# A change to a kernel

A Trainium2 kernel in raw Bass. Each change is traced through the code before it is run; then its result is given, and at the end why.

## The inputs

The reference program's inputs, by name, type and shape:

~~~text
x: float32 [128, 32, 128]
itok_B_0_8: int32 [128]
itok_B_0_2: int32 [128]
L0_cond_W1: float32 [10, 128, 32]
L0_cond_b1: float32 [10, 32]
L0_cond_W2: float32 [10, 32, 128]
L0_cond_b2: float32 [10, 128]
L0_cond_gamma: float32 [10, 128]
L0_cond_beta: float32 [10, 128]
L0_ffn_w_gate: float32 [512, 128]
L0_ffn_w_up: float32 [512, 128]
L0_ffn_w_down: float32 [128, 512]
L1_cond_wi: float32 [5, 128, 512]
L1_cond_wo: float32 [5, 512, 128]
L1_cond_swi: float32 [2, 128, 512]
L1_cond_swo: float32 [2, 512, 128]
L1_cond_g1: float32 [384, 128]
L1_cond_g2: float32 [128, 3]
L1_ffn_ln1_g: float32 [128]
L1_ffn_ln1_b: float32 [128]
L1_ffn_w_qkv: float32 [128, 384]
L1_ffn_b_qkv: float32 [384]
L1_ffn_w_o: float32 [128, 128]
L1_ffn_b_o: float32 [128]
L1_ffn_ln2_g: float32 [128]
L1_ffn_ln2_b: float32 [128]
L1_ffn_gate_w: float32 [128, 8]
L1_ffn_gate_b: float32 [8]
L1_ffn_W1: float32 [8, 128, 512]
L1_ffn_b1: float32 [8, 512]
L1_ffn_W2: float32 [8, 512, 128]
L1_ffn_b2: float32 [8, 128]
~~~

## The kernel

This version passes the check below. Parts that the changes do not touch are left out, as marked.

~~~python
from collections import namedtuple
from contextlib import ExitStack
import numpy as np
import concourse.bass as bass
from concourse import mybir
F32 = mybir.dt.float32
F32R = mybir.dt.float32r
BF16 = mybir.dt.bfloat16
I32 = mybir.dt.int32
ALU = mybir.AluOpType
ACT = mybir.ActivationFunctionType
AX = mybir.AxisListType.X
P = 128
B, S, D = 128, 32, 128
T = B * S
LANG, AD = 10, 32
LA = LANG * AD
INNER = 512
TYPES, NSH = 5, 2
H, DK = 16, 8
E = 8
FF = 512
KF = FF // P
SB = 4
NB = S // SB
W = SB * D
BT = P // S
TT = (B + TYPES * (BT - 1)) // BT
# ... lines 29 to 31 left out
XR = 12
# ... lines 33 to 38 left out
RW = D + 2
# ... lines 40 to 44 left out
B_WO = TYPES * KF
B_SWI = 2 * TYPES * KF
# ... lines 47 to 53 left out
HG = H // 4
# ... lines 55 to 61 stand in the diff
    ctx = ExitStack()
    def sb(name, shape, dt=F32, stack=None):
        return (stack or ctx).enter_context(nc.sbuf_tensor(name, shape, dt))
    def pb(name, shape, dt=F32, stack=None):
        return (stack or ctx).enter_context(nc.psum_tensor(name, shape, dt))
    def sem(name, stack=None):
        if name in kept:
            return kept[name]
# ... lines 70 to 80 stand in the diff
        x1t = sb("x1t", [P, S, D])
        ident = sb("ident", [P, P])
        tri = sb("tri", [P, P])
        ones = sb("ones", [P, P])
        hmask = sb("hmask", [P, HG])
        low_part = sb("low_part", [P, 1])
        type_slot = sb("type_slot", [P, S], I32)
        type_of_tile = sb("type_of_tile", [1, TT], I32)
# ... lines 89 to 91 left out
        x1_dram = nc.dram_tensor("x1_dram", (T, D), F32, kind="Internal").ap()
        xs_dram = nc.dram_tensor("xs_dram", (TT * P, D), F32, kind="Internal").ap()
        eo_dram = nc.dram_tensor("eo_dram", (TT * P, D), F32, kind="Internal").ap()
# ... lines 95 to 97 left out
        rowT = sb("p_rowT", [P, NT], I32)
        spread = sb("p_spread", [P, P])
        tile_of = sb("p_tile_of", [P, NT])
        none = sb("p_none", [P, RW])
        half = sb("p_half", [P, SB])
        vs = sb("p_vs", [P, SB, BT, HG + 1, GW])
        wgm = sb("p_wgm", [P, 3 * D])
        lng = sb("p_lng", [P, 1])
        lnb = sb("p_lnb", [P, 1])
        bcol = sb("p_bcol", [P, 2])
        bqk = sb("p_bqk", [P, 2])
        bkm = sb("p_bkm", [P, HG])
        bv = sb("p_bv", [P, D])
        quad = sb("p_quad", [P, BT])
        wo = sb("p_wo", [P, D])
        bo = sb("p_bo", [P, D])
        g1 = sb("p_g1", [P, 3, D])
        g2 = sb("p_g2", [P, 3])
        gT = sb("p_gT", [P, 3, B])
        gw = sb("p_gw", [P, E])
        gwm = sb("p_gwm", [P, E])
        gbias = sb("p_gbias", [P, E])
        gb2 = sb("p_gb2", [P, E])
        c = sb("p_c", [P, 2 * E + ET])
        wide = sb("p_wide", [P, E])
        base = sb("p_base", [P, E])
        trash = sb("p_trash", [P, XR])
        part = sb("p_part", [P, 1])
        idt = sb("p_idt", [P, 2, NT])
        trib = sb("p_trib", [P, P], BF16)
        oneb = sb("p_oneb", [P, P], BF16)
        run = sb("p_run", [P, E])
        b1, b2, ln2 = sb("b1", [E * KF, P]), sb("b2", [P, E * D]), sb("ln2", [P, 2])
        bT = sb("p_bT", [P, E * KF])
        cws = sb("cws", [P, NSH * KF, 2, D], F32R)
# ... lines 133 to 143 stand in the diff
                w1 = sb("w1a", [P, LA], stack=layer0)
                w2 = sb("w2a", [P, 3, D], stack=layer0)
                bias1 = sb("bias1", [P, LA], F32R, layer0)
                tab = sb("tab", [P, 3, D], F32R, layer0)
                lang1h = sb("lang1h", [P, B], F32R, layer0)
                gb = sb("gb", [P, 2, D], stack=layer0)
                wgq = sb("wgq", [P, INNER], BF16, layer0)
                wuq = sb("wuq", [P, INNER], BF16, layer0)
                wdq = sb("wdq", [P, KF, D], BF16, layer0)
                wsc = sb("wsc", [P, 4], stack=layer0)
                KT = [(0, P), (P, P), (2 * P, LA - 2 * P)]
                zero = sb("zero", [P, ZW], stack=layer0)
                x_loaded = [sem(f"x_loaded{q}") for q in range(NB)]
# ... lines 157 to 167 stand in the diff
        combine(nc, sb, sem, x1t, y_dram, out)
def carry(eng, signal):
    eng.wait_ge(signal, 1)
def after(eng, signal, value):
    if not (isinstance(value, int) and value <= 0):
        eng.wait_ge(signal, value)
def rolled(eng, step, tiles, unroll, drain, tail=1, head=1):
    for t in range(head * unroll):
        step(t // unroll, t, t % unroll)
    rounds = tiles // unroll
    with eng.Fori(head, rounds - tail) as n:
        for c in range(unroll):
            step(n, unroll * n + c, c)
    for t in range(tiles - tail * unroll, tiles + drain):
        step(t // unroll, t, t % unroll)
# ... lines 183 to 186 left out
def setup(nc, a, sb, pb, sem, x1, ident, tri, ones, hmask, low_part, type_slot, type_of_tile, xs_dram,
          w1, w2, bias1, tab, lang1h, gb, wgq, wuq, wdq, wsc, KT, zero, x_loaded, w_loaded, rows_cleared):
    with ExitStack() as st:
# ... lines 190 to 209 left out
        offs = sb("s_offs", [P, TYPES], stack=st)
# ... lines 211 to 223 left out
        cleared, diag, sums, means, tabs, ranks, ty1h, step, gbd = (
            sem("s_" + n, st) for n in
            ("cleared", "diag", "sums", "means", "tabs", "ranks", "ty1h", "step", "gbd"))
        C_I, C_T, C_1, C_H, C_M, C_P, C_S, C_J = np.cumsum([0, P, P, P, HG, 1, TYPES, S]).tolist()
        with nc.Block(no_gpsimd_drain=True) as block:
# ... lines 229 to 328 left out
            def _(pe):
                pe.wait_ge(ty1h, 1)
                nc.tensor.matmul(ps2[:, 0:TYPES], ones[:], t1h[:], start=True, stop=True)
                nc.tensor.matmul(ps3[:, 0:TYPES], tri[:], t1h[:], start=True, stop=True).then_inc(ranks, 1)
                pe.wait_ge(tabs, 1)
# ... lines 334 to 345 stand in the diff
        aT = sb("l_aT", [P, W], stack=st)
# ... lines 347 to 351 left out
        half = sb("l_half", [P, SB], stack=st)
# ... lines 353 to 373 left out
        turns = pb("l_turns", [P, SB, D], stack=st)
        pz = [pb(f"l_pz{n}", [P, W], stack=st) for n in range(2)]
        pa = pb("l_pa", [P, W], stack=st)
# ... lines 377 to 383 stand in the diff
        names = ("x_turned xT_made z_made hid_made a_made aT_made a_turned y_made stats mv_made ve_made rs_made "
                 "nm_made ng_made nrm_made amx_made sc_made qs_made xq_made xq_turned xqT_made g_prod u_prod g_made m_made "
                 "am_made sc2_made qs2_made mq_made m_turned mqT_made o_made x1_made parted halfed magic_made hid_padded").split()
        s_ = {n: sem("l_" + n, st) for n in names}
        (x_turned, xT_made, z_made, hid_made, a_made, aT_made, a_turned, y_made, stats, mv_made, ve_made, rs_made,
# ... lines 389 to 394 stand in the diff
            return 0 <= p < NP2
        with nc.Block(no_gpsimd_drain=True) as block:
            @block.tensor
            def _(pe):
# ... lines 399 to 463 left out
                def down(p):
                    pe.wait_ge(mqT_made, 2 * p + 2)
                    after(pe, x1_made, p)
                    for n in range(2):
                        for k in range(KF):
# ... lines 469 to 493 stand in the diff
                        down(2 * i - 1)
# ... lines 495 to 506 stand in the diff
                    act.wait_ge(x_turned, b + 1)
                    after(act, z_made, NK * (b - 1))
                    act.activation(xT[:, b % 2], turns[:].rearrange("p u d -> p (u d)"), ACT.Copy).then_inc(xT_made, 1)
# ... lines 510 to 529 left out
                def quantise(p):
# ... lines 531 to 536 left out
                    act.activation(sd[:, p % 2, :], sc2[:, p % 2, :], ACT.Identity, bias=zero[:, 0:1],
                                   scale=wsc[:, 3:4]).then_inc(sd_made, 1)
                def inner_turned(p):
                    for n, src in enumerate((pm, pa)):
                        act.wait_ge(m_turned, 2 * p + n + 1)
                        if n == 0:
                            after(act, o_made, p)
# ... lines 544 to 559 stand in the diff
                        inner_turned(2 * i - 1)
                    if block_ok(i):
# ... lines 562 to 564 left out
                    if block_ok(i + 3):
                        hidden(i + 3, 1)
# ... lines 567 to 577 stand in the diff
                def residual(b):
                    dve.wait_ge(a_turned, b + 1)
                    after(dve, nm_made, b - 1)
                    nc.vector.tensor_tensor(y[:, b % 2], turns[:], x1[:, b * SB:(b + 1) * SB, :], ALU.add).then_inc(y_made, 1)
# ... lines 582 to 624 left out
                def outer(p):
                    dve.wait_ge(o_made, p + 1)
                    dve.wait_ge(sd_made, p + 1)
                    for n in range(2):
# ... lines 629 to 656 stand in the diff
                    sp.wait_ge(x1_made, 2 * b + 2)
                    sp.dma_start(x1_dram.rearrange("(b s) d -> b s d", b=B)[:, b * SB:(b + 1) * SB, :],
                                 x1[:, b * SB:(b + 1) * SB, :]).then_inc(x1_stored, 16)
                sp.dma_start(raw[:], a["cw"][:, B_SWI:B_SWO, :]).then_inc(raw_loaded, 16)
                sp.dma_start(cwo[:], a["cw"][:, B_SWO:CB, :]).then_inc(wo_loaded, 16)
# ... lines 662 to 678 left out
            def _(pool):
# ... lines 680 to 697 left out
                def part(n):
                    c = slice(n * KF, (n + 1) * KF)
                    pool.wait_ge(raw_loaded, 16)
                    pool.tensor_copy(cws[:, c, 0], raw[:, c]).then_inc(parted, 1)
                    pool.wait_ge(parted, 2 * n + 1)
# ... lines 703 to 710 stand in the diff
                pool.memset(half[:], -0.5).then_inc(halfed, 1)
                pool.wait_ge(halfed, 1)
                pool.wait_ge(rows_cleared, 16)
                for i in range(FIRST, LAST + 1):
# ... lines 715 to 719 left out
                    if 0 <= i - FIRST < NSH:
                        part(i - FIRST)
# ... lines 722 to 746 stand in the diff
        h = sb("e_h", [P, 2, FF], stack=st)
        y = sb("e_y", [P, R, D], stack=st)
        pT = [pb(f"e_pT{q}", [P, 512], stack=st) for q in range(2)]
        pa = [pb(f"e_pa{q}", [P, 512], stack=st) for q in range(2)]
        pc = [pb(f"e_pc{q}", [P, 512], stack=st) for q in range(2)]
        py = [pb(f"e_py{q}", [P, 512], stack=st) for q in range(2)]
        loaded = [sem(f"e_loaded{q}", st) for q in range(U)]
        w_held = sem("e_w_held", st)
# ... lines 755 to 768 stand in the diff
                    if within(t + U, TT):
                        sp.wait_ge(x_turned, t + 1)
                        sp.dma_start(xs[:, c], xs_dram[bass.ds((t + U) * P, P), :]).then_inc(loaded[c], 16)
# ... lines 772 to 781 stand in the diff
            @block.gpsimd
            def _(pool):
                pool.memset(none[:], 0.0)
                pool.memset(half[:], -0.5).then_inc(halfed, 1)
                pool.wait_ge(halfed, 1)
                pool.memset(vs[:], 0.0).then_inc(ones_made, 1)
                pool.wait_ge(ones_made, 1)
                pool.tensor_copy(vs[:, :, :, HG, :].rearrange("p u b (g c) -> p (u b) g c", g=HG)[:, :, :, 0:HG],
                                 quad[:, None, None, :].to_broadcast([P, SB * BT, HG, HG]))
# ... lines 791 to 829 stand in the diff
                    return held[place]
# ... lines 831 to 846 left out
                def second(n, t, c, place):
# ... lines 848 to 850 left out
                    pe.wait_ge(a_made, t + 1)
                    pe.wait_ge(c_made, t + 1)
                    for k in range(KF):
                        last = nc.tensor.matmul(py[q][:, 0:D], h[:, q, k * P:(k + 1) * P],
# ... lines 855 to 864 stand in the diff
                    if within(t, TT):
                        first(n, t, c)
                    if within(t + 2, TT):
                        turn(*behind(n, t, c, -2, U))
# ... lines 869 to 879 stand in the diff
                    q = c % 2
                    act.wait_ge(x_turned, t + 1)
                    after(act, c_summed, t - 1)
                    act.activation(xT[:, q], pT[q][:, 0:P], ACT.Copy).then_inc(xT_made, 1)
                def hold(n, t, c):
# ... lines 885 to 887 left out
                    act.activation(to, w1[:, bass.ds(e * KF, KF), :], ACT.Copy).then_inc(w_held, 1)
                def hidden(n, t, c):
                    q = c % 2
# ... lines 891 to 898 stand in the diff
                def step(n, t, c):
                    if within(t + 2, TT):
                        hold(*behind(n, t, c, -2, U))
                    if within(t, TT):
                        hidden(n, t, c)
# ... lines 904 to 914 stand in the diff
                    q = c % 2
                    dve.wait_ge(c_summed, t + 1)
                    after(dve, y_summed, t - 1)
                    nc.vector.tensor_scalar(h[:, q, HF:FF], pc[q][:, 0:HF], 0.0, None, ALU.max).then_inc(c_made, 1)
                def result(n, t, c):
# ... lines 920 to 922 left out
                    nc.vector.tensor_copy(y[:, c % R], py[q][:, 0:D]).then_inc(y_made, 1)
                def step(n, t, c):
                    if within(t, TT):
# ... lines 926 to 982 stand in the diff
    VW = GW + DK
    HR = 4
    NH = NSH * KF
    KH = KF // 2
# ... lines 987 to 993 stand in the diff
        ew = sb("u_ew", [P, 2, SB, D], stack=st)
        mid = sb("u_mid", [P, SB, D], stack=st)
        xh = sb("u_xh", [P, 2, W], F32R, st)
        xl = sb("u_xl", [P, 2, W], F32R, st)
# ... lines 998 to 1026 left out
        gx, ge, wgt = (sb("u_" + n, [P, 3], stack=st) for n in ("gx", "ge", "wgt"))
# ... lines 1028 to 1031 left out
        both = sb("u_both", [P, SB, E], BF16, st)
# ... lines 1033 to 1061 left out
        pz = [pb(f"u_pz{n}", [P, W], stack=st) for n in range(2)]
        py = pb("u_py", [P, W], stack=st)
# ... lines 1064 to 1071 left out
        s_ = {n: sem("u_" + n, st) for n in names}
        (ew_made, x_turned, xh_made, xl_made, z_made, hh_made, s_made, mid_made,
         c_made, cb_made, stats1, mv1_made, ve1_made, rs1_made, nm_made, n_turned, nT_made, q_summed, k_summed,
         v_summed, qT_made, km_made, vtok_made, v_stored, vs_loaded, scored, mx_made, sub_made, p_made, p_turned,
         ptT_made, pv_made, ri_made, o_made, o_turned, oT_made, projected, x2_made, x1_added, stats2, mv2_made, ve2_made,
# ... lines 1077 to 1086 stand in the diff
        v_sent = [sem(f"v_sent{q}", st) for q in range(XR)]
        (v_held, v_turned, vxT_made, va_summed, vc_summed, va_made, vc_made, vy_summed, vbw_made, vto_made, vy_made, early_step,
         dealt) = (sem(n, st) for n in "v_held v_turned vxT_made va_summed vc_summed va_made vc_made vy_summed vbw_made vto_made "
                   "vy_made u_early_step u_dealt".split())
        C_W, C_O, C_T = 0, E, 2 * E
# ... lines 1092 to 1112 left out
        with nc.Block(no_gpsimd_drain=True) as block:
# ... lines 1114 to 1662 left out
            def _(act):
                def gate(i, n):
                    if i != -1:
                        return
                    if n == 0:
                        act.wait_ge(g_summed, 1)
                        act.activation(gT[:, 0], pe_[:, 0:B], ACT.Copy).then_inc(gT_made, 1)
                    elif n == 1:
                        act.wait_ge(g_first, 1)
# ... lines 1672 to 1678 stand in the diff
                    after(act, z_made, NH * (i - 1))
                    act.activation(xh[:, i % 2], pt_[:], ACT.Copy).then_inc(xh_made, 1)
# ... lines 1681 to 1745 left out
                def hidden_row(t):
                    act.wait_ge(va_summed, by_act(t))
                    after(act, vy_summed, t - 1)
                    z, ks = (pz[t % 2], range(KF)) if t < AT else (va(t), range(KH))
                    for k in ks:
# ... lines 1751 to 1757 stand in the diff
                        hidden(i, 0, 2)
# ... lines 1759 to 2423 left out
~~~

## The check

Each version is built for the chip and then run in the instruction-level simulator with its race detector on. The run must end, and the outputs must be finite and agree with the reference within bounds. A version can fail by a data race, a semaphore race, a deadlock, NaN or inf, wrong values, a read of memory that it has not written, or a refusal by the build. The simulator fills memory that was never written with NaN and refuses most reads of bytes that still belong to an earlier tile.

## Change 1, to the kernel above

~~~diff
--- before.py
+++ after.py
@@ -55,7 +55,7 @@
 GW = D // HG
 NT = T // P
 LO = 32
-Prepared = namedtuple("Prepared", """rowT spread tile_of none half vs x10 wraw wgm lng lnb bcol bqk bkm bvr bv
+Prepared = namedtuple("Prepared", """rowT spread tile_of none half vs wraw wgm lng lnb bcol bqk bkm bvr bv
                       quad wo bo g1 g2 gT gw gwm gbias gb2 c wide base trash part idt
                       trib oneb run trashi bT""")
 def adaln_ffn_moe_kernel(nc, a, out):
@@ -70,11 +70,10 @@
         handle = sems[-1].enter_context(nc.semaphore(name))
         numbers.append(handle.num)
         return handle
-    def reuse_semaphores():
-        nc.all_engine_barrier(sems_to_clear=range(min(numbers), max(numbers) + 1))
-        sems.pop().close()
+    def close_semaphores():
+        spent = range(min(numbers), max(numbers) + 1)
         sems.append(ctx.enter_context(ExitStack()))
-        numbers.clear()
+        return spent
     with ctx:
         kept = {"b_sent": ctx.enter_context(nc.semaphore("b_sent"))}
         sems, numbers = [ctx.enter_context(ExitStack())], []
@@ -133,11 +132,10 @@
         cwo = sb("cwo", [P, NSH * KF, D])
         with ExitStack() as cond:
             cwt = sb("cwt", [P, B_SWI, D], stack=cond)
-            x10 = sb("p_x10", [P, D], stack=cond)
             wraw = sb("p_wraw", [P, 3 * D], stack=cond)
             bvr = sb("p_bvr", [P, D], stack=cond)
             trashi = sb("p_trashi", [P, XR, TAG], I32, cond)
-            prep = Prepared(*(rowT, spread, tile_of, none, half, vs, x10, wraw, wgm, lng, lnb, bcol, bqk, bkm, bvr, bv, quad, wo,
+            prep = Prepared(*(rowT, spread, tile_of, none, half, vs, wraw, wgm, lng, lnb, bcol, bqk, bkm, bvr, bv, quad, wo,
                       bo, g1, g2, gT, gw, gwm, gbias, gb2, c, wide, base, trash, part, idt, trib, oneb, run, trashi, bT))
             with ExitStack() as layer0:
                 x1 = sb("x1", [P, S, D], stack=layer0)
@@ -157,11 +155,12 @@
                 w_loaded, rows_cleared = sem("w_loaded"), sem("rows_cleared")
                 setup(nc, a, sb, pb, sem, x1, ident, tri, ones, hmask, low_part, type_slot, type_of_tile, xs_dram,
                       w1, w2, bias1, tab, lang1h, gb, wgq, wuq, wdq, wsc, KT, zero, x_loaded, w_loaded, rows_cleared)
-                layer_zero(nc, a, sb, pb, sem, x1, ident, w1, w2, bias1, tab, lang1h, gb, KT, wgq, wuq, wdq, wsc,
+                layer_zero(nc, a, sb, pb, sem, x1, ident, ones, tri, hmask, low_part, w1, w2, bias1, tab, lang1h, gb, KT, wgq, wuq, wdq, wsc,
                            type_slot, xs_dram, x1_dram, rows_dram, zero, cwt, cws, cwo, b1, b2, ln2, prep, x_loaded, w_loaded, rows_cleared)
-            typed_experts(nc, sb, pb, sem, ident, ones, tri, hmask, low_part, type_slot, type_of_tile, x1_dram, x1t, xs_dram, eo_dram,
-                          cwt[:, 0:B_WO], cwt[:, B_WO:B_SWI], cws, cwo, b1, ln2, prep)
-        reuse_semaphores()
+            spent = close_semaphores()
+            typed_experts(nc, sb, pb, sem, ident, ones, type_of_tile, x1_dram, x1t, xs_dram, eo_dram,
+                          cwt[:, 0:B_WO], cwt[:, B_WO:B_SWI], prep, spent)
+        sems[0].close()
         biases = (b1, b2, ln2, sb("w2", [P, E * FF]), sb("w1", [P, E * FF]))
         layer_one(nc, a, sb, pb, sem, ident, ones, hmask, type_slot, x1t, eo_dram, v_dram, rows_dram, y_dram,
                   cws, cwo, prep, expert_of_tile, row_of_tile, row_low, row_high, biases)
@@ -334,12 +333,27 @@
                 nc.tensor.matmul(ps4[:, 0:2 * D], lang1h[:], tab[:, 0:2, :], start=True, stop=True).then_inc(gbd, 1)
                 pe.wait_ge(sums, 1)
                 nc.tensor.matmul(ps[:, 0:3], ones[:], tot[:], start=True, stop=True).then_inc(means, 1)
-def layer_zero(nc, a, sb, pb, sem, x1, ident, w1, w2, bias1, tab, lang1h, gb, KT, wgq, wuq, wdq, wsc,
+def layer_zero(nc, a, sb, pb, sem, x1, ident, ones, tri, hmask, low_part, w1, w2, bias1, tab, lang1h, gb, KT, wgq, wuq, wdq, wsc,
                type_slot, xs_dram, x1_dram, rows_dram, zero, cwt, cws, cwo, b1, b2, ln2, prep, x_loaded, w_loaded, rows_cleared):
     NK = len(KT)
     NP2 = S // 2
     FIRST, LAST = -4, NB
+    C_W, C_O, C_T = 0, E, 2 * E
     with ExitStack() as st:
+        (rowT, spread, tile_of, none, half_row, vs, wraw, wgm, lng, lnb, bcol, bqk, bkm, bvr, bv, quad, wo, bo, g1,
+         g2, gT, gw, gwm, gbias, gb2, c, wide, base, trash, part_of, idt, trib, oneb, run, trashi, bT) = prep
+        quarter = sb("l_quarter", [P, BT], stack=st)
+        gslot = sb("l_gslot", [P, NT], stack=st)
+        slotf = sb("l_slotf", [P, 1], stack=st)
+        lnb2 = sb("l_lnb2", [P, 2], stack=st)
+        lnbc = sb("l_lnbc", [P, P], stack=st)
+        perm = sb("l_perm", [P, P], stack=st)
+        bnat = sb("l_bnat", [P, 2], stack=st)
+        offs = sb("l_offs", [P, P], stack=st)
+        place = sb("l_place", [P, 2], stack=st)
+        xh = sb("l_xh", [P, B], F32R, st)
+        xl = sb("l_xl", [P, B], F32R, st)
+        gh = sb("l_gh", [P, NSH, FF], stack=st)
         slots_cleared = sem("slots_cleared", st)
         xT = sb("l_xT", [P, 2, W], stack=st)
         hid = sb("l_hid", [P, 2, 3, W], stack=st)
@@ -377,7 +391,8 @@
         pg = pb("l_pg", [P, INNER], stack=st)
         pu = pb("l_pu", [P, INNER], stack=st)
         pm = pb("l_pm", [P, INNER], stack=st)
-        po = pb("l_po", [P, 2, D], stack=st)
+        po = pb("l_po", [P, 2 + NSH, D], stack=st)
+        sums_bank = turns[:].rearrange("p u d -> p (u d)")
         raw_loaded = sem("l_raw_loaded", st)
         sent = sem("b_sent", st)
         x1_stored, wo_loaded = sem("l_x1_stored", st), sem("l_wo_loaded", st)
@@ -389,6 +404,11 @@
          nm_made, ng_made, nrm_made, amx_made, sc_made, qs_made, xq_made, xq_turned, xqT_made, g_prod, u_prod, g_made, m_made,
          am_made, sc2_made, qs2_made, mq_made, m_turned, mqT_made, o_made, x1_made, parted, halfed,
          magic_made, hid_padded) = (s_[n] for n in names)
+        once = ("part_made spread_made gslot_made g_turned g_high g_low rows_summed lnb_made offs_made b_summed bnat_made "
+                "b_turned b_made trash_made wide_made g_z gh_made g_summed").split()
+        o_ = {n: sem("l_" + n, st) for n in once}
+        (part_made, spread_made, gslot_made, g_turned, g_high, g_low, rows_summed, lnb_made, offs_made, b_summed, bnat_made,
+         b_turned, b_made, trash_made, wide_made, g_z, gh_made, g_summed) = (o_[n] for n in once)
         def block_ok(b):
             return 0 <= b < NB
         def pair_ok(p):
@@ -469,25 +489,70 @@
                             last = nc.tensor.matmul(po[:, n, :], mqT[:, n, k * P:(k + 1) * P], wdq[:, k, :],
                                                     start=(k == 0), stop=(k == KF - 1))
                     last.then_inc(o_made, 1)
+                def gate_turn():
+                    pe.wait_ge(x1_made, 1)
+                    pe.wait_ge(xqT_made, NB)
+                    nc.tensor.transpose(turns[:, 0, :], x1[:, 0, :], ident[:]).then_inc(g_turned, 1)
+                def gate_first(n):
+                    pe.wait_ge(g_low, 1)
+                    pe.wait_ge(parted, 2 * NSH)
+                    after(pe, gh_made, n)
+                    for k in range(KF):
+                        w = n * KF + k
+                        nc.tensor.matmul(turns[:, k, :], cws[:, w, 0], xh[:], start=True, stop=False)
+                        nc.tensor.matmul(turns[:, k, :], cws[:, w, 0], xl[:], start=False, stop=False)
+                        last = nc.tensor.matmul(turns[:, k, :], cws[:, w, 1], xh[:], start=False, stop=True)
+                    last.then_inc(g_z, 1)
+                def gate_second(n):
+                    pe.wait_ge(gh_made, n + 1)
+                    pe.wait_ge(wo_loaded, 16 * 20)
+                    for k in range(KF):
+                        last = nc.tensor.matmul(po[:, 2 + n, :], cwo[:, n * KF + k], gh[:, n, k * B:(k + 1) * B],
+                                                start=(k == 0), stop=(k == KF - 1))
+                    last.then_inc(g_summed, 1)
+                def sums_of_biases():
+                    pe.wait_ge(gh_made, NSH)
+                    pe.wait_ge(spread_made, 1)
+                    pe.wait_ge(gslot_made, 1)
+                    nc.tensor.matmul(sums_bank[:, D:D + NT], spread[:], gslot[:], start=True, stop=True).then_inc(rows_summed, 1)
+                    pe.wait_ge(lnb_made, 1)
+                    pe.wait_ge(offs_made, 1)
+                    nc.tensor.matmul(sums_bank[:, 2 * D:2 * D + 2], wraw[:, 0:D], lnb2[:], start=True, stop=True)
+                    nc.tensor.matmul(sums_bank[:, 2 * D + 2:2 * D + 4], wraw[:, D:2 * D], lnb2[:], start=True, stop=True)
+                    nc.tensor.matmul(sums_bank[:, 0:D], lnbc[:], wraw[:, 2 * D:3 * D], start=True, stop=True)
+                    nc.tensor.transpose(sums_bank[:, 3 * D:3 * D + E * KF], b1[:], ident[0:E * KF, 0:E * KF])
+                    nc.tensor.matmul(sums_bank[:, 2 * D + 4:2 * D + 4 + E], offs[:], gw[:], start=True, stop=True).then_inc(b_summed, 1)
+                def turn_bias():
+                    pe.wait_ge(bnat_made, 1)
+                    nc.tensor.matmul(sums_bank[:, 3 * D + E * KF:3 * D + E * KF + 2], perm[:], bnat[:], start=True, stop=True)\
+                        .then_inc(b_turned, 1)
                 pe.wait_ge(w_loaded, 16 * 4)
                 pe.wait_ge(hid_padded, 1)
                 for i in range(FIRST, LAST + 1):
                     if block_ok(i):
                         up(2 * i, 0)
+                    if i == NB - 1:
+                        gate_turn()
                     if block_ok(i + 2):
                         second(i + 2)
                     if block_ok(i):
                         up(2 * i, 1)
+                    if i == NB - 1:
+                        gate_first(0)
                     if block_ok(i + 2):
                         turn_back(i + 2)
                     if block_ok(i + 3):
                         first(i + 3, 0)
                     if pair_ok(2 * i - 1):
                         turn_inner(2 * i - 1)
+                    if i == NB:
+                        turn_bias()
                     if block_ok(i + 1):
                         turn_rows(i + 1)
                     if block_ok(i):
                         up(2 * i + 1, 0)
+                    if i == NB - 1:
+                        gate_first(1)
                     if block_ok(i + 3):
                         first(i + 3, 1)
                     if pair_ok(2 * i - 1):
@@ -495,12 +560,17 @@
                     if block_ok(i):
                         up(2 * i + 1, 1)
                         turn_inner(2 * i)
+                    if i == NB - 1:
+                        gate_second(0)
                     if block_ok(i + 3):
                         first(i + 3, 2)
                     if block_ok(i + 4):
                         turn_x(i + 4)
                     if block_ok(i):
                         down(2 * i)
+                    if i == NB - 1:
+                        gate_second(1)
+                        sums_of_biases()
             @block.scalar
             def _(act):
                 def turned(b):
@@ -544,16 +614,26 @@
                         act.activation(mqT[:, n, :], src[:], ACT.Copy, bias=-MAGIC).then_inc(mqT_made, 1)
                 act.dma_start(rows_dram.rearrange("(p a r) d -> p a (r d)", p=P, r=ZW // RW),
                               zero[:, None, :].to_broadcast([P, ROWS * RW // (P * ZW), ZW])).then_inc(slots_cleared, 16)
+                def gate_high():
+                    act.wait_ge(g_turned, 1)
+                    act.activation(xh[:], turns[:, 0, :], ACT.Copy).then_inc(g_high, 1)
+                def gate_hidden(n):
+                    act.wait_ge(g_z, n + 1)
+                    act.activation(gh[:, n], sums_bank, ACT.Relu).then_inc(gh_made, 1)
                 act.wait_ge(magic_made, 1)
                 for i in range(FIRST, LAST + 1):
                     if block_ok(i):
                         gate(2 * i, 0)
+                    if i == NB - 1:
+                        gate_high()
                     if block_ok(i + 2):
                         sums(i + 2)
                     if block_ok(i):
                         gate(2 * i, 1)
                     if pair_ok(2 * i - 1):
                         quantise(2 * i - 1)
+                    if i == NB - 1:
+                        gate_hidden(0)
                     if block_ok(i + 3):
                         hidden(i + 3, 0)
                     if pair_ok(2 * i - 1):
@@ -567,11 +647,16 @@
                     if block_ok(i):
                         gate(2 * i + 1, 1)
                         quantise(2 * i)
+                    if i == NB - 1:
+                        gate_hidden(1)
+                    if block_ok(i):
                         inner_turned(2 * i)
                     if block_ok(i + 3):
                         hidden(i + 3, 2)
                     if block_ok(i + 4):
                         turned(i + 4)
+                act.wait_ge(g_summed, NSH)
+                act.activation(gT[:, 1:3], po[:, 2:2 + NSH, :], ACT.Copy)
                 act.wait_ge(slots_cleared, 16)
             @block.vector
             def _(dve):
@@ -629,28 +714,95 @@
                         v = x1[:, 2 * p + n, :]
                         last = nc.vector.scalar_tensor_tensor(v, po[:, n, :], sd[:, p % 2, n:n + 1], v, ALU.mult, ALU.add)
                     last.then_inc(x1_made, 1)
+                def gate_low():
+                    dve.wait_ge(g_high, 1)
+                    nc.vector.tensor_tensor(xl[:], turns[:, 0, :], xh[:].bitcast(F32), ALU.subtract).then_inc(g_low, 1)
+                def spread_constants():
+                    dve.wait_ge(wo_loaded, 16 * 20)
+                    nc.vector.tensor_reduce(quarter[:], ident[:].rearrange("p (t k) -> p k t", k=BT), AX, ALU.add)\
+                        .then_inc(part_made, 1)
+                    nc.vector.tensor_reduce(tile_of[:], ident[:].rearrange("p (t k) -> p t k", k=BT), AX, ALU.add)
+                    nc.vector.tensor_copy(slotf[:], type_slot[:, 0:1]).then_inc(part_made, 1)
+                    nc.vector.tensor_copy(lnb2[:], lnb[:].to_broadcast([P, 2]))
+                    nc.vector.tensor_copy(lnbc[:], lnb[:].to_broadcast([P, P])).then_inc(lnb_made, 1)
+                    dve.wait_ge(part_made, 2)
+                    nc.vector.tensor_copy(spread[:].rearrange("p (k s) -> p k s", k=BT),
+                                          quarter[:, :, None].to_broadcast([P, BT, S])).then_inc(spread_made, 1)
+                    nc.vector.tensor_scalar(gslot[:], tile_of[:], slotf[:, 0:1], None, ALU.mult).then_inc(gslot_made, 1)
+                    nc.vector.tensor_copy(offs[:], ln2[:, 1:2].to_broadcast([P, P])).then_inc(offs_made, 1)
+                def weight_constants():
+                    for n in range(2):
+                        nc.vector.tensor_scalar(wgm[:, n * D:(n + 1) * D].rearrange("p (g j d) -> p j g d", g=HG, j=HG),
+                                                wraw[:, n * D:(n + 1) * D].rearrange("p (j g d) -> p j g d", g=HG, j=HG),
+                                                lng[:, 0:1], None, ALU.mult)
+                    nc.vector.tensor_scalar(wgm[:, 2 * D:3 * D], wraw[:, 2 * D:3 * D], lng[:, 0:1], None, ALU.mult)
+                    nc.vector.tensor_copy(perm[:].rearrange("p (g j d) -> p j g d", g=HG, j=HG),
+                                          ident[:].rearrange("p (j g d) -> p j g d", g=HG, j=HG))
+                    nc.vector.tensor_scalar(gwm[:], gw[:], ln2[:, 0:1], None, ALU.mult)
+                    nc.vector.tensor_copy(trib[:], tri[:])
+                    nc.vector.tensor_copy(oneb[:], ones[:])
+                def route_constants_made():
+                    nc.vector.tensor_copy(trash[:], trashi[:, :, 1]).then_inc(trash_made, 1)
+                    nc.vector.tensor_scalar(wide[:], c[:, C_W:C_O], -1.0, float(E), ALU.mult, ALU.add).then_inc(wide_made, 1)
+                    dve.wait_ge(trash_made, 1)
+                    nc.vector.tensor_scalar(part_of[:], trash[:, 0:1], -float(2 * T), None, ALU.add).then_inc(trash_made, 1)
+                    dve.wait_ge(wide_made, 1)
+                    nc.vector.tensor_scalar(base[:], wide[:], float(T + P), None, ALU.mult)
+                    nc.vector.tensor_scalar(run[:], wide[:], float(T + P), None, ALU.mult)
+                    dve.wait_ge(trash_made, 2)
+                    for k in range(2):
+                        nc.vector.tensor_scalar(place[:, k:k + 1], part_of[:], float(NT), float(k * T), ALU.mult, ALU.add).then_inc(trash_made, 1)
+                    dve.wait_ge(trash_made, 4)
+                    for k in range(2):
+                        nc.vector.tensor_scalar(idt[:, k], c[:, C_T:C_T + NT], 1.0 / P, place[:, k:k + 1], ALU.mult, ALU.add)
+                def sums_taken():
+                    dve.wait_ge(b_summed, 1)
+                    nc.vector.tensor_tensor(bnat[:], sums_bank[:, 2 * D:2 * D + 4].rearrange("p (w n) -> p w n", w=2)[:, :, 0],
+                                            bcol[:], ALU.add).then_inc(bnat_made, 1)
+                    dve.wait_ge(rows_summed, 1)
+                    nc.vector.tensor_scalar(rowT[:], sums_bank[:, D:D + NT], low_part[:, 0:1], None, ALU.add)
+                    nc.vector.tensor_copy(bT[:], sums_bank[:, 3 * D:3 * D + E * KF])
+                    nc.vector.tensor_tensor(bv[:], sums_bank[:, 0:D], bvr[:], ALU.add)
+                    nc.vector.tensor_tensor(gb2[:], sums_bank[:, 2 * D + 4:2 * D + 4 + E], gbias[:], ALU.add)
+                def bias_taken():
+                    dve.wait_ge(b_turned, 1)
+                    nc.vector.tensor_copy(bqk[:], sums_bank[:, 3 * D + E * KF:3 * D + E * KF + 2]).then_inc(b_made, 1)
+                    dve.wait_ge(b_made, 1)
+                    nc.vector.tensor_scalar(bkm[:], hmask[:], bqk[:, 1:2], None, ALU.mult)
                 nc.vector.memset(hid[KT[-1][1]:P, :, NK - 1, :], 0.0).then_inc(hid_padded, 1)
                 nc.vector.memset(magic[:], MAGIC).then_inc(magic_made, 1)
                 for i in range(FIRST, LAST + 1):
                     if block_ok(i):
                         inner(2 * i, 0)
+                    if i == NB - 1:
+                        gate_low()
                     if block_ok(i + 1):
                         rows(i + 1)
                     if block_ok(i + 2):
                         residual(i + 2)
+                    if i == NB - 1:
+                        route_constants_made()
                     if block_ok(i):
                         inner(2 * i, 1)
                     if block_ok(i + 2):
                         statistics(i + 2)
+                    if i == NB - 2:
+                        spread_constants()
                     if block_ok(i):
                         scales(2 * i)
                         inner(2 * i + 1, 0)
+                    if i == NB:
+                        bias_taken()
                     if pair_ok(2 * i - 1):
                         outer(2 * i - 1)
+                    if i == NB - 2:
+                        weight_constants()
                     if block_ok(i):
                         inner(2 * i + 1, 1)
                         scales(2 * i + 1)
                         outer(2 * i)
+                    if i == NB - 1:
+                        sums_taken()
             @block.sync
             def _(sp):
                 def store(b):
@@ -703,8 +855,6 @@
                     pool.tensor_tensor(cws[:, c, 1], raw[:, c], cws[:, c, 0].bitcast(F32), ALU.subtract).then_inc(parted, 1)
                 def scatter(p):
                     pool.wait_ge(x1_made, p + 1)
-                    if p == 0:
-                        pool.tensor_copy(prep.x10[:], x1[:, 0, :])
                     for s in (2 * p, 2 * p + 1):
                         pool.indirect_dma_start(xs_dram, bass.IndirectOffsetOnAxis(ap=type_slot[:, s:s + 1], axis=0),
                                                 x1[:, s, :], None).then_inc(sent, 16)
@@ -722,25 +872,12 @@
                     if pair_ok(2 * i - 1):
                         scatter(2 * i - 1)
                 pool.wait_ge(sent, 16 * S)
-def typed_experts(nc, sb, pb, sem, ident, ones, tri, hmask, low_part, type_slot, type_of_tile, x1_dram, x1t, xs_dram, eo_dram,
-                  w1, w2, cws, cwo, b1, gbc, prep):
+def typed_experts(nc, sb, pb, sem, ident, ones, type_of_tile, x1_dram, x1t, xs_dram, eo_dram, w1, w2, prep, spent):
     U, V, R = TILE_UNROLL, 3, 3
     HF = FF // 2
-    C_W, C_O, C_T = 0, E, 2 * E
     with ExitStack() as st:
-        (rowT, spread, tile_of, none, half, vs, x10, wraw, wgm, lng, lnb, bcol, bqk, bkm, bvr, bv, quad, wo, bo, g1,
-         g2, gT, gw, gwm, gbias, gb2, c, wide, base, trash, part, idt, trib, oneb, run, trashi, bT) = prep
-        quarter = sb("e_quarter", [P, BT], stack=st)
-        gslot = sb("e_gslot", [P, NT], stack=st)
-        slotf = sb("e_slotf", [P, 1], stack=st)
-        lnb2 = sb("e_lnb2", [P, 2], stack=st)
-        lnbc = sb("e_lnbc", [P, P], stack=st)
-        perm = sb("e_perm", [P, P], stack=st)
-        bnat = sb("e_bnat", [P, 2], stack=st)
-        offs = sb("e_offs", [P, P], stack=st)
-        place = sb("e_place", [P, 2], stack=st)
-        xh = sb("e_xh", [P, B], F32R, st)
-        xl = sb("e_xl", [P, B], F32R, st)
+        none, half, vs, quad = prep.none, prep.half, prep.vs, prep.quad
+        warm = sb("e_warm", [P, 1], stack=st)
         xs = sb("e_xs", [P, U, D], stack=st)
         held_w = sb("e_held_w", [P, V, FF], stack=st)
         xT = sb("e_xT", [P, 2, P], stack=st)
@@ -755,14 +892,11 @@
         stored = [sem(f"e_stored{q}", st) for q in range(R)]
         x_turned, xT_made, a_summed, c_summed, a_made, c_made, y_summed, y_made = (
             sem("e_" + n, st) for n in ("x_turned", "xT_made", "a_summed", "c_summed", "a_made", "c_made", "y_summed", "y_made"))
-        names = ("part_made spread_made gslot_made g_turned g_high g_low rows_summed lnb_made offs_made wg_made b_summed bnat_made "
-                 "b_turned b_made trash_made wide_made g_z gh_made g_summed halfed ones_made xt_loaded").split()
-        s_ = {n: sem("e_" + n, st) for n in names}
-        (part_made, spread_made, gslot_made, g_turned, g_high, g_low, rows_summed, lnb_made, offs_made, wg_made, b_summed, bnat_made,
-         b_turned, b_made, trash_made, wide_made, g_z, gh_made, g_summed, halfed, ones_made, xt_loaded) = (s_[n] for n in names)
+        halfed, ones_made, xt_loaded = (sem("e_" + n, st) for n in ("halfed", "ones_made", "xt_loaded"))
         with nc.Block(no_gpsimd_drain=True) as block:
             @block.sync
             def _(sp):
+                sp.sem_clear(spent)
                 for q in range(U):
                     sp.dma_start(xs[:, q], xs_dram[q * P:(q + 1) * P, :]).then_inc(loaded[q], 16)
                 def step(n, t, c):
@@ -772,10 +906,13 @@
                     if within(t - 2, TT):
                         sp.wait_ge(y_made, t - 1)
                         sp.dma_start(eo_dram[bass.ds((t - 2) * P, P), :], y[:, (c - 2) % R]).then_inc(stored[(c - 2) % R], 16)
-                for i in range(NB):
+                def load_rows(i):
                     sp.dma_start(x1t[:, i * SB:(i + 1) * SB, :], x1_dram[i * W:(i + 1) * W, :].rearrange("(u p) d -> p u d", p=P))\
                         .then_inc(xt_loaded, 16)
-                rolled(sp, step, TT, U, 2)
+                for t in range(TT + 2):
+                    step(t // U, t, t % U)
+                    if t % SB == SB - 1 and t // SB < NB:
+                        load_rows(t // SB)
                 sp.wait_ge(xt_loaded, 16 * NB)
                 for q in range(R):
                     sp.wait_ge(stored[q], 16 * (TT // R))
@@ -791,39 +928,6 @@
             @block.tensor
             def _(pe):
                 held = {}
-                def gate_first():
-                    pe.wait_ge(a_made, TT)
-                    pe.wait_ge(c_made, TT)
-                    pe.wait_ge(g_low, 1)
-                    for n, z in enumerate((pa[0], pc[0])):
-                        for k in range(KF):
-                            w, o = n * KF + k, z[:, k * B:(k + 1) * B]
-                            nc.tensor.matmul(o, cws[:, w, 0], xh[:], start=True, stop=False)
-                            nc.tensor.matmul(o, cws[:, w, 0], xl[:], start=False, stop=False)
-                            last = nc.tensor.matmul(o, cws[:, w, 1], xh[:], start=False, stop=True)
-                        last.then_inc(g_z, 1)
-                def gate_second(n):
-                    pe.wait_ge(gh_made, n + 1)
-                    for k in range(KF):
-                        last = nc.tensor.matmul(py[1][:, n * B:(n + 1) * B], cwo[:, n * KF + k], h[:, n, k * B:(k + 1) * B],
-                                                start=(k == 0), stop=(k == KF - 1))
-                    last.then_inc(g_summed, 1)
-                def sums_of_biases():
-                    pe.wait_ge(xT_made, TT)
-                    pe.wait_ge(spread_made, 1)
-                    pe.wait_ge(gslot_made, 1)
-                    nc.tensor.matmul(pT[0][:, 0:NT], spread[:], gslot[:], start=True, stop=True).then_inc(rows_summed, 1)
-                    pe.wait_ge(y_made, TT)
-                    pe.wait_ge(lnb_made, 1)
-                    pe.wait_ge(offs_made, 1)
-                    nc.tensor.matmul(py[0][:, 0:2], wraw[:, 0:D], lnb2[:], start=True, stop=True)
-                    nc.tensor.matmul(py[0][:, 2:4], wraw[:, D:2 * D], lnb2[:], start=True, stop=True)
-                    nc.tensor.matmul(py[0][:, D:2 * D], lnbc[:], wraw[:, 2 * D:3 * D], start=True, stop=True)
-                    nc.tensor.transpose(py[0][:, 3 * D:3 * D + E * KF], b1[:], ident[0:E * KF, 0:E * KF])
-                    nc.tensor.matmul(py[0][:, 2 * D:2 * D + E], offs[:], gw[:], start=True, stop=True).then_inc(b_summed, 1)
-                def turn_bias():
-                    pe.wait_ge(bnat_made, 1)
-                    nc.tensor.matmul(pT[1][:, 0:2], perm[:], bnat[:], start=True, stop=True).then_inc(b_turned, 1)
                 def weights_of(t, place):
                     if place not in held:
                         held[place] = pe.value_load(type_of_tile[0:1, bass.ds(t, 1)], min_val=0, max_val=TYPES - 1)
@@ -855,10 +959,8 @@
                                                 w2[:, bass.ds(e * KF + k, 1), :].rearrange("p o d -> p (o d)"),
                                                 start=(k == 0), stop=(k == KF - 1))
                     last.then_inc(y_summed, 1)
-                nc.tensor.transpose(py[0][:, 0:B], x10[:], ident[:]).then_inc(g_turned, 1)
                 turn(0, 0, 0)
                 turn(0, 1, 1)
-                pe.wait_ge(g_low, 1)
                 def step(n, t, c):
                     if c == 0:
                         held.clear()
@@ -869,11 +971,6 @@
                     if within(t - 1, TT):
                         second(*behind(n, t, c, 1, U), c - 1)
                 rolled(pe, step, TT, U, 1)
-                gate_first()
-                sums_of_biases()
-                gate_second(0)
-                turn_bias()
-                gate_second(1)
             @block.scalar
             def _(act):
                 def turned(n, t, c):
@@ -891,8 +988,7 @@
                     act.wait_ge(a_summed, t + 1)
                     after(act, y_summed, t - 1)
                     act.activation(h[:, q, 0:HF], pa[q][:, 0:HF], ACT.Relu).then_inc(a_made, 1)
-                act.wait_ge(g_turned, 1)
-                act.activation(xh[:], py[0][:, 0:B], ACT.Copy).then_inc(g_high, 1)
+                act.activation(warm[:], ones[:, 0:1], ACT.Exp)
                 for t in range(2):
                     hold(0, t, t)
                     turned(0, t, t)
@@ -904,11 +1000,6 @@
                     if within(t + 2, TT):
                         turned(*behind(n, t, c, -2, U))
                 rolled(act, step, TT, U, 0)
-                for n, z in enumerate((pa[0], pc[0])):
-                    act.wait_ge(g_z, n + 1)
-                    act.activation(h[:, n], z[:], ACT.Relu).then_inc(gh_made, 1)
-                act.wait_ge(g_summed, 2)
-                act.activation(gT[:, 1:3].rearrange("p j b -> p (j b)"), py[1][:, 0:2 * B], ACT.Copy)
             @block.vector
             def _(dve):
                 def hidden(n, t, c):
@@ -926,57 +1017,7 @@
                         hidden(n, t, c)
                     if within(t - 1, TT):
                         result(*behind(n, t, c, 1, U))
-                def constants_made():
-                    nc.vector.tensor_reduce(quarter[:], ident[:].rearrange("p (t k) -> p k t", k=BT), AX, ALU.add)\
-                        .then_inc(part_made, 1)
-                    nc.vector.tensor_reduce(tile_of[:], ident[:].rearrange("p (t k) -> p t k", k=BT), AX, ALU.add)
-                    nc.vector.tensor_copy(slotf[:], type_slot[:, 0:1]).then_inc(part_made, 1)
-                    nc.vector.tensor_copy(lnb2[:], lnb[:].to_broadcast([P, 2]))
-                    nc.vector.tensor_copy(lnbc[:], lnb[:].to_broadcast([P, P])).then_inc(lnb_made, 1)
-                    dve.wait_ge(part_made, 2)
-                    nc.vector.tensor_copy(spread[:].rearrange("p (k s) -> p k s", k=BT),
-                                          quarter[:, :, None].to_broadcast([P, BT, S])).then_inc(spread_made, 1)
-                    nc.vector.tensor_scalar(gslot[:], tile_of[:], slotf[:, 0:1], None, ALU.mult).then_inc(gslot_made, 1)
-                    nc.vector.tensor_copy(offs[:], gbc[:, 1:2].to_broadcast([P, P])).then_inc(offs_made, 1)
-                    for n in range(2):
-                        nc.vector.tensor_scalar(wgm[:, n * D:(n + 1) * D].rearrange("p (g j d) -> p j g d", g=HG, j=HG),
-                                                wraw[:, n * D:(n + 1) * D].rearrange("p (j g d) -> p j g d", g=HG, j=HG),
-                                                lng[:, 0:1], None, ALU.mult).then_inc(wg_made, 1)
-                    nc.vector.tensor_scalar(wgm[:, 2 * D:3 * D], wraw[:, 2 * D:3 * D], lng[:, 0:1], None, ALU.mult).then_inc(wg_made, 1)
-                    nc.vector.tensor_copy(perm[:].rearrange("p (g j d) -> p j g d", g=HG, j=HG),
-                                          ident[:].rearrange("p (j g d) -> p j g d", g=HG, j=HG))
-                    nc.vector.tensor_scalar(gwm[:], gw[:], gbc[:, 0:1], None, ALU.mult)
-                    nc.vector.tensor_copy(trib[:], tri[:])
-                    nc.vector.tensor_copy(oneb[:], ones[:])
-                    nc.vector.tensor_copy(trash[:], trashi[:, :, 1]).then_inc(trash_made, 1)
-                    nc.vector.tensor_scalar(wide[:], c[:, C_W:C_O], -1.0, float(E), ALU.mult, ALU.add).then_inc(wide_made, 1)
-                    dve.wait_ge(trash_made, 1)
-                    nc.vector.tensor_scalar(part[:], trash[:, 0:1], -float(2 * T), None, ALU.add).then_inc(trash_made, 1)
-                    dve.wait_ge(wide_made, 1)
-                    nc.vector.tensor_scalar(base[:], wide[:], float(T + P), None, ALU.mult)
-                    nc.vector.tensor_scalar(run[:], wide[:], float(T + P), None, ALU.mult)
-                    dve.wait_ge(trash_made, 2)
-                    for k in range(2):
-                        nc.vector.tensor_scalar(place[:, k:k + 1], part[:], float(NT), float(k * T), ALU.mult, ALU.add).then_inc(trash_made, 1)
-                    dve.wait_ge(trash_made, 4)
-                    for k in range(2):
-                        nc.vector.tensor_scalar(idt[:, k], c[:, C_T:C_T + NT], 1.0 / P, place[:, k:k + 1], ALU.mult, ALU.add)
-                dve.wait_ge(g_high, 1)
-                nc.vector.tensor_tensor(xl[:], py[0][:, 0:B], xh[:].bitcast(F32), ALU.subtract).then_inc(g_low, 1)
-                constants_made()
                 rolled(dve, step, TT, U, 1)
-                dve.wait_ge(rows_summed, 1)
-                nc.vector.tensor_scalar(rowT[:], pT[0][:, 0:NT], low_part[:, 0:1], None, ALU.add)
-                dve.wait_ge(b_summed, 1)
-                nc.vector.tensor_tensor(bnat[:], py[0][:, 0:4].rearrange("p (w n) -> p w n", w=2)[:, :, 0], bcol[:], ALU.add)\
-                    .then_inc(bnat_made, 1)
-                nc.vector.tensor_copy(bT[:], py[0][:, 3 * D:3 * D + E * KF])
-                nc.vector.tensor_tensor(bv[:], py[0][:, D:2 * D], bvr[:], ALU.add)
-                nc.vector.tensor_tensor(gb2[:], py[0][:, 2 * D:2 * D + E], gbias[:], ALU.add)
-                dve.wait_ge(b_turned, 1)
-                nc.vector.tensor_copy(bqk[:], pT[1][:, 0:2]).then_inc(b_made, 1)
-                dve.wait_ge(b_made, 1)
-                nc.vector.tensor_scalar(bkm[:], hmask[:], bqk[:, 1:2], None, ALU.mult)
 def layer_one(nc, a, sb, pb, sem, ident, ones, hmask, type_slot, x1t, eo_dram, v_dram, rows_dram, y_dram,
               cws, cwo, prep, expert_of_tile, row_of_tile, row_low, row_high, biases):
     SC = 1.0 / float(np.sqrt(DK))
@@ -987,7 +1028,7 @@
     VU, VV = 8, 3
     with ExitStack() as st:
         b1, b2, gbc, ew2, ew1 = biases
-        (rowT, spread, tile_of, none, half, vs, x10, wraw, wgm, lng, lnb, bcol, bqk, bkm, bvr, bv, quad, wo, bo, g1,
+        (rowT, spread, tile_of, none, half, vs, wraw, wgm, lng, lnb, bcol, bqk, bkm, bvr, bv, quad, wo, bo, g1,
          g2, gT, gw, gwm, gbias, gb2, c, wide, base, trash, part, idt, trib, oneb, run, trashi, bT) = prep
         wtok = sb("u_wtok", [P, NT, 3], stack=st)
         gwts = sb("u_gwts", [P, NT, 3], stack=st)
@@ -1077,10 +1118,10 @@
          rs2_made, row_made, h_turned, hT_made, copied, summed, l_made, topped, found, dl_made, chosen, totals, prefix, ex_made,
          w1_step, weighed, ranked, placed, picked, slotted, tagged) = (s_[n] for n in names)
         once = ("e0_loaded g_summed gT_made g_first gr_made g_second gate_step ge_made gwts_made wtok_summed wtok_made "
-                "end_step late_loaded exp_ready").split()
+                "end_step late_loaded").split()
         o_ = {n: sem("u_" + n, st) for n in once}
         (e0_loaded, g_summed, gT_made, g_first, gr_made, g_second, gate_step, ge_made, gwts_made, wtok_summed, wtok_made,
-         end_step, late_loaded, exp_ready) = (o_[n] for n in once)
+         end_step, late_loaded) = (o_[n] for n in once)
         eo_loaded = [sem(f"u_eo_loaded{q}", st) for q in range(2)]
         sent = [sem(f"u_sent{q}", st) for q in range(RB)]
         v_loaded = [sem(f"v_loaded{q}", st) for q in range(VU)]
@@ -1672,7 +1713,6 @@
                         act.activation(gr[:], pf[:, 0:B], ACT.Relu).then_inc(gr_made, 1)
                     else:
                         act.wait_ge(gate_step, 2)
-                        act.wait_ge(exp_ready, 1)
                         act.activation(ge[:], gx[:], ACT.Exp).then_inc(ge_made, 1)
                 def high(i):
                     act.wait_ge(x_turned, i + 1)
@@ -1751,7 +1791,6 @@
                         last = act.activation(vh[:, t % 2, k * P:(k + 1) * P], z[:, k * P:(k + 1) * P], ACT.Relu,
                                               bias=bT[:, bass.ds(named[t] * KF + k, 1)])
                     last.then_inc(va_made, 1)
-                act.activation(ge[:], half[:, 0:3], ACT.Exp).then_inc(exp_ready, 1)
                 for i in range(FIRST, NB):
                     if ok(i):
                         hidden(i, 0, 1)
~~~

### Trace

1. The hunks in order.
 - `Prepared`, `prep` and layer_one's unpack lose `x10`.
 - `reuse_semaphores` (barrier with clear) becomes `close_semaphores`. `spent` goes to typed_experts, where SP runs `sp.sem_clear(spent)`, and `sems[0].close()` follows.
 - layer_zero gains small SBUF tensors, `gh`, `xh` and `xl`. `po` grows from [P,2,D] to [P,4,D], and `sums_bank` is a view of `turns`.
 - 18 once-only semaphores move in. The PE gains gate_turn, gate_first, gate_second, sums_of_biases and turn_bias.
 - ACT gains gate_high, gate_hidden and a final `gT` copy. DVE gains gate_low, spread_constants, weight_constants, route_constants_made, sums_taken and bias_taken.
 - Pool loses the `x10` copy.
 - typed_experts loses all of this work, unrolls its SP loop and adds a `warm` Exp. layer_one loses `exp_ready`.

2. Semaphores. After `close_semaphores`, `sem` allocates from a new stack, so typed_experts takes numbers outside `spent`. Can the clear meet a live wait? The waits on the old numbers sit in the setup and layer_zero blocks, which come before this block. layer_one takes the freed numbers only after this block. `b_sent` is in `kept`, and its number never enters `numbers`. How a block's end joins the engines is not printed; nothing printed contradicts the order.

3. Space. PSUM in layer_zero: `turns` 4*128*4 = 2048 bytes, two `pz`, `pa`, `pg`, `pu`, `pm`, and `po` now 4*128*4 = 2048. That is eight banks, exactly 16 KiB. SBUF grows by about 6.8 KB (`gh` 4096, five tensors of 512, `gslot` 128, small ones), less `x10`. The whole total cannot be formed from the printed lines.

4. gate_turn, at i = NB-1 = 7. It waits `x1_made` 1, so x1[:,0,:] is final, and `xqT_made` 8, so the last block's chain residual, statistics, normalise, turn_rows has ended. turn_back(7) ran at i=5 and turn_rows(7) at i=6, so no ordinary user of `turns` remains. The PE writes `turns[:,0]`; ACT reads it after `g_turned`; DVE reads it after `g_high`; gate_first(0) waits `g_low`. Each access to this bank is fenced here.

5. gate_first. Each k runs its three matmuls to the end before the next `start=True`, so clearing the bank's written bits breaks no open group. gate_first(1) waits `gh_made` 1, which follows ACT's read of the bank. sums_of_biases waits `gh_made` 2. Closed by those two waits.

6. Can these waits deadlock? PE at i=7: up(14,0), gate_turn, up(14,1), gate_first(0), turn_inner(13), up(15,0), gate_first(1), down(13), up(15,1), turn_inner(14), gate_second(0), down(14), gate_second(1), sums_of_biases.
 ACT: gate(14,0), gate_high, gate(14,1), quantise(13), gate_hidden(0), inner_turned(13), the gates of 15, quantise(14), gate_hidden(1), inner_turned(14).
 gate_hidden(0) needs only gate_first(0), which needs gate_low, placed after inner(14,0). down(13) needs inner_turned(13), whose turn_inner(13) comes before gate_first(1). At i=8 bias_taken waits for turn_bias, which follows turn_inner(15); that depends on scales(15) of i=7. No cycle appears. The count 16*20 on `wo_loaded` rests on omitted load lines.

7. gate_second(0) and `po`. It waits `gh_made` 1 and `wo_loaded` 320, then writes `po[:, 2, :]`. down(13) just before it wrote `po[:, 0:2]`, and DVE's outer(13) reads those columns after `o_made` 14. Is the PE held until that read ends? The wait for it is `after(pe, x1_made, p)` in down(14), with value 14, and down(14) is issued after gate_second(0). turn_inner(14) depends on quantise(14) and so on scales(14), which DVE issues before outer(13). What the printed lines carry shows nothing that puts outer(13) before gate_second(0).
 The columns differ but the bank is the same 2 KiB, on all four quadrants. The Trainium skill's PSUM page says that a TensorE write with a VectorE access on one bank and quadrant collides even at disjoint columns. gate_second(1) after down(14) has the same relation to outer(14), whose `x1_made` 15 is first awaited by down(15).

8. The end of ACT. `act.wait_ge(g_summed, NSH)` is met during i=7. Then `act.activation(gT[:, 1:3], po[:, 2:2 + NSH, :], ACT.Copy)` runs right after ACT's i=8 work, which ends with inner_turned(15). That step's `mqT_made` 32 is also what releases down(15) on the PE, writing `po[:, 0:2]`. Does anything separate the two? ACT does not wait `o_made` 16, and down(15) does not wait for ACT's copy. Both are released at nearly the same moment, and outer(15) on DVE then reads the bank too. Nothing orders ACT's read against the PE's write in one bank.

9. turn_bias and `sums_bank`. DVE's sums_taken waits `b_summed`, so all of sums_of_biases is in the bank before it reads. It raises `bnat_made` with its first instruction and then reads `rowT`, `bT`, `bv` and `gb2` from the same bank. turn_bias waits only `bnat_made`, then writes columns 416 and 417 of that bank. turn_inner(15) before it waits on scales(15), which comes earlier on DVE than sums_taken. The removed code wrote `pT[1]`, another bank. This is a third unordered pair.

10. Remaining places. `tile_of` precedes the `part_made` 2 increment on the strict FIFO of DVE, and gslot waits for it. `gwm` and `offs` follow `wo_loaded`. SP's static loop issues load_rows at t = 3, 7, ..., 31, eight loads, matching 16*NB. `warm` reads `ones`, written in setup. The `exp_ready` removal takes out both the increment and its wait. `x10` has no remaining printed reader.

11. Forecast. The values should come out right, since the columns never overlap and no accumulation group is broken. The weak point is bank sharing: `po` is used by PE, DVE and ACT with no order between the gate's half and the pair's half, and `sums_bank` is written by turn_bias during DVE's reads. The first met is gate_second(0) against outer(13); the ACT copy against down(15) is the most likely to overlap. The expected failure is a PSUM bank conflict.

Verdict before the run: it fails with a data race (chance of passing: 27 in 100).

### Result

The version failed with a data race.

~~~text
PsumBankConflict: PSUM bank conflict (core 0): PE WRITE(l_po) and the earlier DVE READ(l_po) both use PSUM bank 7, partitions 0-31, and nothing orders them: the earlier instruction is DVE instruction #334 and engine PE is only synchronized with DVE instructions through #332.
Prior Instruction I-2042 : DVE TensorScalarPtr out=[dt.float32@x1_set+3456:[[4096, 128], [1, 128]]] in=[dt.float32@l_po_set+128:[[512, 128], [1, 128]], dt.float32@l_sd_set+3:[[4, 128], [1, 1]], dt.float32@x1_set+3456:[[4096, 128], [1, 128]]] op0=AluOpType.mult reverse0=False op1=AluOpType.add reverse1=False apply_transpose=False is_tensor_scalar_addr=False is_scalar_tensor_tensor=True is_tensor_tensor_scan=False negate_second_output=False  update:S[l_x1_made]++1
Current Instruction I-1019 :  PE Matmult wait:S[l_wo_loaded]>=320 out=[dt.float32@l_po_set+256:[[512, 128], [1, 128]]] in=[dt.float32@l_gh_set:[[1024, 128], [1, 128]], dt.float32@cwo_set:[[1024, 128], [1, 128]]] start_tensor_calc=True stop_tensor_calc=False tile_size=(128, 128) tile_position=(0, 0) 
~~~

## Trying a fix

Step 7 found this fault: I-1019 is gate_second(0)'s write at `po[:, 2]`, and #334 is outer(13)'s read of `po[:, 1]`, with PE ordered only through #332. The repair awaits `x1_made` 14 and 15 before the two gate halves, 16 before ACT's copy (step 8), and a late `bnat_made` (step 9).

~~~diff
--- before.py
+++ after.py
@@ -507,4 +507,5 @@
                     pe.wait_ge(gh_made, n + 1)
                     pe.wait_ge(wo_loaded, 16 * 20)
+                    pe.wait_ge(x1_made, NP2 - 2 + n)
                     for k in range(KF):
                         last = nc.tensor.matmul(po[:, 2 + n, :], cwo[:, n * KF + k], gh[:, n, k * B:(k + 1) * B],
@@ -524,5 +525,5 @@
                     nc.tensor.matmul(sums_bank[:, 2 * D + 4:2 * D + 4 + E], offs[:], gw[:], start=True, stop=True).then_inc(b_summed, 1)
                 def turn_bias():
-                    pe.wait_ge(bnat_made, 1)
+                    pe.wait_ge(bnat_made, 2)
                     nc.tensor.matmul(sums_bank[:, 3 * D + E * KF:3 * D + E * KF + 2], perm[:], bnat[:], start=True, stop=True)\
                         .then_inc(b_turned, 1)
@@ -657,4 +658,5 @@
                         turned(i + 4)
                 act.wait_ge(g_summed, NSH)
+                act.wait_ge(x1_made, NP2)
                 act.activation(gT[:, 1:3], po[:, 2:2 + NSH, :], ACT.Copy)
                 act.wait_ge(slots_cleared, 16)
@@ -764,5 +766,5 @@
                     nc.vector.tensor_copy(bT[:], sums_bank[:, 3 * D:3 * D + E * KF])
                     nc.vector.tensor_tensor(bv[:], sums_bank[:, 0:D], bvr[:], ALU.add)
-                    nc.vector.tensor_tensor(gb2[:], sums_bank[:, 2 * D + 4:2 * D + 4 + E], gbias[:], ALU.add)
+                    nc.vector.tensor_tensor(gb2[:], sums_bank[:, 2 * D + 4:2 * D + 4 + E], gbias[:], ALU.add).then_inc(bnat_made, 1)
                 def bias_taken():
                     dve.wait_ge(b_turned, 1)
~~~

Each gate write now follows the last outer read of its bank, ACT's copy follows outer(15), and turn_bias follows all five reads by sums_taken. The new waits could deadlock only if outer(13) or outer(14) needed later PE work; their printed inputs come from up(15) and down(14) or earlier. No space or semaphore is added. The clear of `spent` and the moved typed_experts work remain the main risk. Chance of passing: 77 in 100.

The patched version passed the check.

The pass bears out the cause for the reported pair. No run tested the waits of `gate_second(1)`, ACT's copy or `turn_bias` alone, and the patched version was not run on a chip. The patch cures the fault and keeps the gate sums in `po`. The PE now waits for `outer(13)` and `outer(14)` before the two gate halves, and ACT's copy waits for `outer(15)`. The added waits are on the PE and ACT, and they form no deadlock in this run. The deadlock argument before the run named only `outer(13)` and `outer(14)`. ACT's wait also needs `outer(15)`, and the higher count in `turn_bias` needs the end of `sums_taken`, whose own waits are met by `sums_of_biases`, earlier on the PE.

## Why change 1 failed

The deciding rule is that two engines must be ordered on one PSUM bank and quadrant, whatever columns each touches; the Trainium skill's PSUM page states it. Before the change the gate sums went to `py[1]` after the tile loop, and `sums_of_biases` had awaited `y_made` TT before `gate_second(0)`. On a chip, accesses that met in time could raise an error and give wrong reads.

The trace in hindsight. Step 7 decided it, naming the exact pair, the late `x1_made` 14 and the bank rule. Step 11's "The values should come out right" does not hold for a chip where the accesses overlap: the PSUM page says that overlapping readers mostly get wrong data, even from disjoint columns. Its claim that the ACT copy is "the most likely to overlap" is a guess. The pairs of steps 8 and 9 are unordered in the printed lines, but no run reported them; the patched version orders both. It also passes with the changes of steps 2 and 10, the SBUF growth of step 3 and the wider `po`. Steps 2, 3 and 6 leaned on left-out lines.

To carry over. When a new matmul is put into spare columns of a PSUM tensor already in use, check that the new write is ordered after every other engine's earlier access to the same bank and quadrants, not only that the next write of the old columns is. Check in the same way that the reader of the new columns is ordered against the other engines' accesses to that bank and those quadrants, those that come later included.
